# A change to a kernel

A Trainium2 kernel in raw Bass. Each change is traced through the code before it is run; then its result is given, and at the end why.

## The inputs

From the reference program:

~~~python
kernel_name = 'mk_xattn_ffn_d2_seqx_r4_bee8a3'
~~~

The reference program's inputs, by name, type and shape:

~~~text
x: float32 [16, 256, 256]
ctx_1024: float32 [16, 77, 256]
L0_ffn_gate_w: float32 [16, 256]
L0_ffn_gate_b: float32 [16]
L0_ffn_We1: float32 [16, 256, 128]
L0_ffn_be1: float32 [16, 128]
L0_ffn_We2: float32 [16, 128, 256]
L0_ffn_be2: float32 [16, 256]
L0_ffn_We3: float32 [16, 256, 128]
L0_ffn_be3: float32 [16, 128]
L0_ffn_ws1: float32 [256, 256]
L0_ffn_bs1: float32 [256]
L0_ffn_ws2: float32 [256, 256]
L0_ffn_bs2: float32 [256]
L0_ffn_ws3: float32 [256, 256]
L0_ffn_bs3: float32 [256]
L1_xattn_w_sim: float32 [768]
L1_xattn_b_sim: float32 [1]
L1_xattn_W_qv: float32 [1024, 256]
L1_xattn_b_qv: float32 [256]
L1_ffn_centroids: float32 [8, 256]
L1_ffn_ln_g: float32 [8, 256]
L1_ffn_ln_b: float32 [8, 256]
L1_ffn_w1: float32 [8, 1024, 256]
L1_ffn_b1: float32 [8, 1024]
L1_ffn_w2: float32 [8, 256, 1024]
L1_ffn_b2: float32 [8, 256]
~~~

## The kernel

This version passes the check below. Parts that the changes do not touch are left out, as marked.

~~~python
from contextlib import ExitStack
import numpy as np
import concourse.bass as bass
from concourse import mybir
ALU = mybir.AluOpType
ACT = mybir.ActivationFunctionType
AX = mybir.AxisListType
F32 = mybir.dt.float32
I32 = mybir.dt.int32
U32 = mybir.dt.uint32
P = 128
B, S, D = 16, 256, 256
C = 77
TOK = B * S
NT = TOK // P
TPB = S // P
KD = D // P
EPS = 1e-5
# ... lines 19 to 27 left out
C_ID, C_TRI, C_ONE, C_IOTA = 0, 128, 256, 384
# ... lines 29 to 38 left out
def flat3(ap):
    return ap.rearrange("p a k n -> p (a k) n")
def flat2(ap):
    return ap.rearrange("p a n -> p (a n)")
# ... lines 43 to 48 left out
U1 = 2
# ... lines 50 to 63 left out
        chain(dve.tensor_tensor(r["mask"], ohs[0], ohs[1], ALU.add))
# ... lines 65 to 81 left out
    for oh, slot in zip(ohs, slots):
# ... lines 83 to 89 left out
class Chain:
    def __init__(self, eng, sem, base=0):
        self.eng, self.sem, self.base, self.n = eng, sem, base, 0
    def __call__(self, ins):
        self.n += 1
        ins.then_inc(self.sem, 1)
        self.eng.wait_ge(self.sem, self.base + self.n)
# ... lines 97 to 99 left out
def build(nc, top, a, out):
    def sb(ctx, name, shape, dt=F32):
        return ctx.enter_context(nc.sbuf_tensor(name, shape, dt))
    def pb(ctx, name, shape, dt=F32):
        return ctx.enter_context(nc.psum_tensor(name, shape, dt))
    def sem(name):
        return top.enter_context(nc.semaphore(name))
    cst = sb(top, "cst", [P, C_WIDE])
    ident = cst[:, C_ID:C_ID + P]
    xres = sb(top, "xres", [P, NT, D])
    ctx_all = sb(top, "ctx_sb", [P, B, D])
    ctx_sb = ctx_all[0:C, :, :]
    mv = sb(top, "mv", [P, NT, 2])
    rstd = sb(top, "rstd", [P, NT])
    nmr = sb(top, "nmr", [P, NT])
    st6 = sb(top, "st6", [P, NT, 6])
    lnt = sb(top, "lnt", [P, 3, NT])
    rows = [sb(top, f"rows{g}", [P, 4, D]) for g in range(2)]
# ... lines 118 to 141 left out
    def norm_tile(dve, dst, t):
        return dve.tensor_scalar(dst, flat2(xres[:, bass.ds(t, 1), :]), rstd[:, bass.ds(t, 1)], nmr[:, bass.ds(t, 1)],
                                 ALU.mult, ALU.add)
    def rstd_steps(dve, chain, s_var, s_root):
        ve, t0, t1 = lnt[:, 0, :], lnt[:, 1, :], lnt[:, 2, :]
# ... lines 147 to 154 left out
    xs0 = nc.dram_tensor("xs0", [NTL0 * P, D], F32).ap()
    ys0 = nc.dram_tensor("ys0", [NTL0 * P, D], F32).ap()
    xs1 = nc.dram_tensor("xs1", [NTL1 * P, D], F32).ap()
    ys1 = nc.dram_tensor("ys1", [NTL1 * P, D], F32).ap()
# ... lines 159 to 161 left out
        for rows in (xs0, xs1):
# ... lines 163 to 177 left out
def phase_warp(nc, a, out_tok, k):
    sb, pb, sem = k["sb"], k["pb"], k["warp_sem"]
    cst, ident, xres, rstd, nmr, lnt, st6 = (k[n] for n in ("cst", "ident", "xres", "rstd", "nmr", "lnt", "st6"))
    x_tok, s_cst = k["x_tok"], k["s_cst"]
    with ExitStack() as ctx:
        ctx_sb = k["ctx_sb"]
        DSK = RPL * STEPS * WCOL
        RSK = (RPL + 1) * SKEW
        CH = (LANES - 1) * RPL * S
        arena = sb(ctx, "w_arena", [P, max(DSK + RSK, CH)])
# ... lines 188 to 203 left out
        xn = [k["rows"][u][:, 0:TPB, :] for u in range(2)]
        xT = [sb(ctx, f"w_xT{u}", [P, KD, S]) for u in range(2)]
# ... lines 206 to 222 left out
        s_ln, s_xnp, s_tp, s_xT, s_sq, s_dd, s_d2 = (sem("w_" + n) for n in ("ln", "xn", "tp", "xT", "sq", "dd", "d2"))
# ... lines 224 to 229 left out
        s_corner, s_st2 = k["sem"]("w_corner"), sem("w_st2")
# ... lines 231 to 286 left out
        def _(act):
# ... lines 288 to 295 left out
            def root(b, u, fresh=False):
# ... lines 297 to 312 left out
        def _(pe):
            pe.wait_ge(s_cst, 16)
            pe.wait_ge(c_in, 16)
            def turn(b, u, fresh=False):
                if not fresh:
                    pe.wait_ge(s_cTs, b - 1)
                pe.wait_ge(s_ctp, b + 1)
                for i in range(TPB):
                    for kb in range(KD):
                        ins = pe.transpose(tpx[u][:, kb, i * P:(i + 1) * P], xn[u][:, i, kb * P:(kb + 1) * P], ident)
                ins.then_inc(s_tp, 1)
                for kb in range(KD):
                    ins = pe.transpose(tpc[u][:, kb, 0:C], path[u][:, kb * P:(kb + 1) * P], ident[0:C, 0:C])
                ins.then_inc(s_cT, 1)
# ... lines 327 to 367 left out
        def _(dve):
# ... lines 369 to 376 left out
            def fetch(b, u):
                for i in range(TPB):
                    k["norm_tile"](dve, xn[u][:, i, :], b * TPB + i)
                dve.tensor_copy(path[u][:, :], flat2(ctx_sb[:, bass.ds(b, 1), :])).then_inc(s_ctp, 1)
            def turned(b, u):
                dve.wait_ge(s_tp, b + 1)
                dve.tensor_copy(xT[u][:, :, :], tpx[u][:, :, :]).then_inc(s_xT, 1)
                dve.wait_ge(s_cT, b + 1)
                dve.tensor_copy(cT[u][:, :, :], tpc[u][:, :, 0:C]).then_inc(s_cTs, 1)
# ... lines 386 to 414 left out
            mask = [max(q - 1, 0) for q in range(32)]
# ... lines 416 to 463 left out
            def stats(b):
                for i in range(TPB):
                    t = b * TPB + i
                    dve.bn_stats(flat2(st6[:, bass.ds(t, 1), :]), flat2(xres[:, bass.ds(t, 1), :])).then_inc(s_st2, 1)
# ... lines 468 to 482 left out
def phase_moe0(nc, a, out_tok, k):
    sb, pb, sem = k["sb"], k["pb"], k["sem"]
    cst, ident, xres, rstd, nmr, lnt = (k[n] for n in ("cst", "ident", "xres", "rstd", "nmr", "lnt"))
    xs, ys, rows, slots, wk = (k[n] for n in ("xs0", "ys0", "rows", "slots", "wk"))
    NE, G4 = E0, E0 // GRP
    NG = TOK // 512
    with ExitStack() as ctx:
        w13 = sb(ctx, "e_w13", [P, KD, NE, 2 * I0])
        w2 = sb(ctx, "e_w2", [P, NE, D])
        b13 = sb(ctx, "e_b13", [P, NE, 2 * I0])
        b2 = sb(ctx, "e_b2", [P, NE, D])
        ws1 = sb(ctx, "e_ws1", [P, KD, 2 * I0])
        ws3 = sb(ctx, "e_ws3", [P, KD, 2 * I0])
        ws2 = sb(ctx, "e_ws2", [P, KD, D])
        bs13 = sb(ctx, "e_bs13", [P, 2, KD])
        bs2 = sb(ctx, "e_bs2", [P, D])
        gw = sb(ctx, "e_gw", [P, KD, NE])
        gb = sb(ctx, "e_gb", [P, NE])
        xT = sb(ctx, "e_xT", [P, NG, KD * 512])
        xT4 = xT[:, :, :].rearrange("p g (k n) -> p g k n", k=KD)
        EARLY = 3
        xn = [rows[0][:, u, :] for u in range(4)]
# ... lines 505 to 511 stand in the diff
        xinT = [v.rearrange("p u (k n) -> p u k n", k=KD) for v in expert_buf(0, 1024)]
        yo, hb, sg, gT = expert_buf(2048, 1024), expert_buf(4096, 1024), expert_buf(6144, 512), expert_buf(7168, 512)
        big = [arena[:, 512 * i:512 * i + 512].rearrange("p (t e) -> p t e", e=NE) for i in range(6)]
        sr, scb, oh1, oh2, t3, mask = big[0], big[1], big[2], big[3], big[4], big[5]
        small = sb(ctx, "e_small", [P, 8, NT * G4])
# ... lines 517 to 519 left out
        r = {"totE": sr.rearrange("p t e -> p (t e)").rearrange("p (e t) -> p e t", e=NE), "t3": t3, "mask": mask,
             "cum": scb.rearrange("p t e -> p (t e)").rearrange("p (e t) -> p e t", e=NE), "sst": sb(ctx, "e_sst", [P, NE + 1])[:, :],
             "ti": sb(ctx, "e_ti", [P, NE], I32)[:, :], "red": small[:, 2, 0:NT],
             "cmp": arena[0:1, 0:NTL0 * NE].rearrange("p (t e) -> p t e", e=NE), "tsum": sb(ctx, "e_tsum", [1, NTL0])[:, :]}
        for i, n in enumerate(("cnt", "tl", "tend", "delta")):
            r[n] = small[:, 3 + i, 0:NE]
        bank = [pb(ctx, f"e_bank{u}", [P, 512]) for u in range(8)]
        w_in = [sem(f"e_w_in{i}") for i in range(5)]
        (s_st, s_var, s_root, s_dve, s_xn, s_tp, s_xT, s_xTall, s_gs, s_gate, s_exp, s_max, s_mask, s_rank, s_slot) = (
            sem("e_" + n) for n in ("st", "var", "root", "dve", "xn_s", "tp", "xT_s", "xTall", "gs", "gate", "exp", "max",
                                    "mask", "rank", "slot"))
        s_h1, s_si, s_h3, s_gsh, s_zp, s_z, s_row = (sem("e_" + n) for n in ("h1", "si", "h3", "gsh_s", "zp", "z", "row"))
        sct = [sem(f"e_sct{u}") for u in range(4)]
        x_in = [sem(f"e_x_in{g}") for g in range(2)]
        y_out = [sem(f"e_y_out{g}") for g in range(2)]
        s_xt, s_xe, s_hh, s_hb, s_sg, s_g, s_gt, s_ge, s_yp, s_yo = (
            sem("e_" + n) for n in ("xt", "xe", "hh", "hb_s", "sg_s", "g", "gt", "ge", "yp", "yo_s"))
        s_c0, s_gpool = sem("e_c0"), sem("e_gpool")
        NH = NTL0 // (2 * U0)
# ... lines 539 to 544 left out
        def _(sp):
            for old in k["old_sems"]:
                sp.sem_clear(old)
            sp.dma_start(gw[:, :, :], a["gate_w"]).then_inc(w_in[0], 16)
# ... lines 549 to 563 left out
            def load(h, g):
                sp.dma_start(rows[g][:, :, :], tiles(xs, h, g)).then_inc(x_in[g], 16)
# ... lines 566 to 568 left out
            def store(h, g):
                sp.wait_ge(s_yo, first(h, g) + U0)
                sp.dma_start(tiles(ys, h, g), yo[g]).then_inc(y_out[g], 16)
# ... lines 572 to 582 left out
            store(NH - 1, 0)
            store(NH - 1, 1)
            for g in range(2):
                sp.wait_ge(y_out[g], 16 * NH)
        @block.gpsimd
        def _(pool):
            with pool.Fori(0, EARLY) as g:
# ... lines 590 to 593 left out
            for t in range(NT):
                pool.wait_ge(s_row, t + 1)
                for i in range(K0):
                    pool.indirect_dma_start(out=xs, out_offset=bass.IndirectOffsetOnAxis(ap=slots[i][:, t:t + 1], axis=0),
                                            in_=xn[t % 4], in_offset=None).then_inc(sct[t % 4], 16)
        @block.scalar
# ... lines 600 to 610 stand in the diff
            with act.Fori(0, NG) as g:
                for i in range(KD):
                    act.wait_ge(s_h1, g * 4 + 2 * i + 1)
                    act.activation(ssh[i], bank[2 * i][:, :], ACT.Silu, bias=bs13[:, 0, i:i + 1]).then_inc(s_si, 1)
                    act.wait_ge(s_h1, g * 4 + 2 * i + 2)
                    act.activation(gsh[i], bank[2 * i + 1][:, :], ACT.Identity, bias=bs13[:, 1, i:i + 1]).then_inc(s_si, 1)
                for q in range(2):
                    act.wait_ge(s_zp, g * 2 + q + 1)
                    act.copy(flat2(xT[:, bass.ds(g, 1), q * 512:(q + 1) * 512]), bank[4 + q][:, :]).then_inc(s_z, 1)
            def turned_in(h, g):
                for u in range(U0):
                    act.wait_ge(s_xt, first(h, g) + u + 1)
                    act.copy(xinT[g][:, u, :, :], bank[4 * g + u][:, 0:D].rearrange("p (k n) -> p k n", k=KD)).then_inc(s_xe, 1)
# ... lines 624 to 627 left out
            def turned_gated(h, g):
                for u in range(U0):
                    act.wait_ge(s_gt, first(h, g) + u + 1)
                    act.copy(gT[g][:, u, :], bank[4 * g + u][:, 0:P]).then_inc(s_ge, 1)
# ... lines 632 to 636 left out
            silu(0, 0)
            half(0, 1, 0, 0)
            with act.Fori(1, NH) as h:
                half(h, 0, h - 1, 1)
                half(h, 1, h, 0)
            turned_gated(NH - 1, 1)
# ... lines 643 to 662 stand in the diff
                        for kb in range(KD):
                            ins = pe.matmul(bank[2 * i + j][:, :], w[:, kb, i * P:(i + 1) * P],
                                            flat2(flat2b(xT4[:, bass.ds(g, 1), kb:kb + 1, :])), start=(kb == 0), stop=(kb == KD - 1))
                        ins.then_inc(s_h1, 1)
                for q in range(4):
                    if q == 0 and not fresh:
                        pe.wait_ge(s_z, g * 2)
                    for i in range(KD):
                        pe.wait_ge(s_gated, (g_gated * 2) + i + 1)
                        ins = pe.matmul(bank[4 + q // 2][:, (q % 2) * D:(q % 2 + 1) * D], gsh[i][:, q * P:(q + 1) * P], ws2[:, i, :],
# ... lines 673 to 676 left out
            with pe.Fori(1, EARLY - 1) as g:
# ... lines 678 to 680 left out
            pe.matmul(bank[7][:, :], cst[:, C_ONE:C_ONE + P], mask.rearrange("p t e -> p (t e)"), start=True, stop=True).then_inc(s_rank, 1)
# ... lines 682 to 685 left out
            pe.wait_ge(s_z, 2 * NG)
            pe.wait_ge(s_slot, 1)
            pe.wait_ge(s_c0, 2 * NG)
# ... lines 689 to 703 left out
            def turn_gated(h, g):
                for u in range(U0):
                    pe.wait_ge(s_g, first(h, g) + u + 1)
                    pe.transpose(bank[4 * g + u][:, 0:P], sg[g][:, u, :], ident).then_inc(s_gt, 1)
            def out_rows(h, g, es):
                for u in range(U0):
                    pe.wait_ge(s_ge, first(h, g) + u + 1)
                    pe.matmul(bank[4 * g + u][:, D:2 * D], gT[g][:, u, :], flat2(w2[:, bass.ds(es[u], 1), :]), start=True, stop=True).then_inc(s_yp, 1)
# ... lines 712 to 722 left out
            with pe.Fori(1, NH) as h:
                es = half(h, 0, h - 1, 1)
                half(h, 1, h, 0, es)
            turn_gated(NH - 1, 1)
            out_rows(NH - 1, 1, experts(pe, NH - 1, 1))
        @block.vector
        def _(dve):
            chain = Chain(dve, s_dve)
# ... lines 731 to 747 stand in the diff
            dve.tensor_tensor(sr, sr, wide(mx), ALU.subtract).then_inc(s_max, 1)
            dve.wait_ge(s_exp, 1)
            chain(dve.tensor_reduce(mx, scb, AX.X, ALU.add))
            chain(dve.reciprocal(t1, mx))
            chain(dve.tensor_tensor(sr, scb, wide(t1), ALU.mult))
            chain(dve.tensor_tensor(scb, sr, gb[:, :].unsqueeze(1).to_broadcast([P, NT, NE]), ALU.add))
            v4 = scb.rearrange("p t (g e) -> p (t g) e", e=GRP)
            hi1, lo1, hi2, lo2, gs, gt = (small[:, i, :] for i in range(6))
# ... lines 756 to 759 left out
            chain(dve.tensor_tensor(gs, hi1, hi2, ALU.max))
# ... lines 761 to 763 left out
            chain(dve.tensor_tensor(gs, gs, gt, ALU.add))
# ... lines 765 to 786 left out
            def row(t):
                if t >= 4:
                    dve.wait_ge(sct[t % 4], 16 * K0 * (t // 4))
                k["norm_tile"](dve, xn[t % 4], t).then_inc(s_row, 1)
# ... lines 791 to 815 left out
            def biased(h, g, es):
                for u in range(U0):
                    dve.wait_ge(s_hh, first(h, g) + u + 1)
                    dve.tensor_tensor(hb[g][:, u, :], bank[4 * g + u][:, D:2 * D], flat2(b13[:, bass.ds(es[u], 1), :]), ALU.add).then_inc(s_hb, 1)
# ... lines 820 to 823 left out
            def results(h, g, es, fresh=False):
                if not fresh:
                    dve.wait_ge(y_out[g], h * 16)
                for u in range(U0):
                    dve.wait_ge(s_yp, first(h, g) + u + 1)
                    dve.tensor_tensor(yo[g][:, u, :], bank[4 * g + u][:, D:2 * D], flat2(b2[:, bass.ds(es[u], 1), :]), ALU.add).then_inc(s_yo, 1)
# ... lines 830 to 845 left out
def phase_xattn(nc, a, out_tok, k):
    sb, sem = k["sb"], k["sem"]
    pb = k["pb"]
    cst, ident, xres, st6, rows, slots, wk = (k[n] for n in ("cst", "ident", "xres", "st6", "rows", "slots", "wk"))
    ones = cst[:, C_ONE:C_ONE + P]
    TPP = 2 * TPB
    with ExitStack() as ctx:
# ... lines 853 to 866 left out
        gmx, erow, esum, battn, tmp = two("gmx", [1, 1]), two("erow", [1, S]), two("esum", [1, 2]), two("battn", [P, TPB]), two("tmp", [P, TPB, D])
        xn, hcT, hqT, prT, wp = (four(n, s) for n, s in (("xn", [P, TPB, D]), ("hcT", [P, KD, S]), ("hqT", [P, KD, S]),
# ... lines 869 to 872 left out
        gat = [sem(f"a_gat{u}") for u in range(4)]
# ... lines 874 to 877 left out
        NH = B // 4
# ... lines 879 to 888 left out
        def _(pool):
            for t in range(NT):
                if t >= 4:
                    pool.wait_ge(q["cb"], t - 3)
                for i in range(K0):
                    pool.indirect_dma_start(out=rows[i][:, t % 4, :], out_offset=None, in_=k["ys0"],
                                            in_offset=bass.IndirectOffsetOnAxis(ap=slots[i][:, t:t + 1], axis=0)
                                            ).then_inc(gat[t % 4], 16)
        @block.scalar
        def _(act):
            def root(p):
# ... lines 900 to 1034 left out
        def _(dve):
            CHAIN = 10
            def combine(p):
                for u in range(TPP):
                    t = p * TPP + u
                    xt = flat2(xres[:, bass.ds(t, 1), :])
                    dve.wait_ge(gat[u], 16 * K0 * (p + 1))
                    dve.scalar_tensor_tensor(xt, rows[0][:, u, :], wk[:, 0, bass.ds(t, 1)], xt, ALU.mult, ALU.add).then_inc(q["c0"], 1)
                for u in range(TPP):
                    t = p * TPP + u
                    xt = flat2(xres[:, bass.ds(t, 1), :])
                    dve.wait_ge(q["c0"], t + 1)
                    dve.scalar_tensor_tensor(xt, rows[1][:, u, :], wk[:, 1, bass.ds(t, 1)], xt, ALU.mult, ALU.add).then_inc(q["cb"], 1)
            def pair_stats(p):
                for u in range(TPP):
                    dve.bn_stats(st4[:, u, :], flat2(xres[:, bass.ds(p * TPP + u, 1), :])).then_inc(q["st"], 1)
            def variances(p):
                chain = Chain(dve, q["ln"], p * CHAIN)
                even, odd = st4[:, :, 0:3], st4[:, :, 3:6]
                dve.wait_ge(q["st"], p * TPP + TPP)
# ... lines 1055 to 1059 left out
                dve.tensor_tensor(ln[:, 4, :], ln[:, 1, :], ln[:, 2, :], ALU.add).then_inc(q["var"], 1)
            def normalise(p, g):
                chain = Chain(dve, q["ln"], p * CHAIN + 5)
                dve.wait_ge(q["root"], p + 1)
# ... lines 1064 to 1068 left out
                dve.scalar_tensor_tensor(ln[:, 8, :], ln[:, 0, :], -0.5, ln[:, 7, :], ALU.mult, ALU.mult).then_inc(q["nmr"], 1)
                dve.wait_ge(q["nmr"], p + 1)
                for u in range(2):
# ... lines 1072 to 1075 left out
                    ins.then_inc(q["xn"], 1)
            def finish(p, u):
                b = p * 2 + u
                dve.wait_ge(q["out"], b + 1)
                dve.tensor_tensor(tmp[u][:, :, :], O[u][:, :].rearrange("p (i d) -> p i d", i=TPB),
                                  bqv[:, :].unsqueeze(1).to_broadcast([P, TPB, D]), ALU.add).then_inc(q["tmp"], 1)
                dve.wait_ge(q["tmp"], b + 1)
                xb = xres[:, bass.ds(b * TPB, TPB), :]
                dve.tensor_tensor(xb, tmp[u][:, :, :], xb, ALU.add).then_inc(q["add"], 1)
            def final_stats(p, u):
                b = p * 2 + u
                for i in range(TPB):
                    dve.bn_stats(flat2(st6[:, bass.ds(b * TPB + i, 1), :]), flat2(xres[:, bass.ds(b * TPB + i, 1), :])).then_inc(q["fst"], 1)
            def half(p, g, before=None, settled=None, more=True):
# ... lines 1090 to 1101 left out
                for u in range(2):
# ... lines 1103 to 1105 left out
                    if more and u == 1:
                        dve.wait_ge(q["cb"], (p + 2) * TPP)
# ... lines 1108 to 1151 left out
            dve.wait_ge(q["cb"], TPP)
# ... lines 1153 to 1168 left out
def phase_moe1(nc, a, out_tok, k):
    sb, pb, sem = k["sb"], k["pb"], k["sem"]
    cst, ident, xres, rstd, nmr, lnt, st6, mv, w1 = (k[n] for n in ("cst", "ident", "xres", "rstd", "nmr", "lnt", "st6", "mv", "l1_w1"))
    xs, ys = k["xs1"], k["ys1"]
    NE = E1
    with ExitStack() as ctx:
        w2 = sb(ctx, "f_w2", [P, FB, NE, D])
        b1 = sb(ctx, "f_b1", [P, NE, FB])
        b2 = sb(ctx, "f_b2", [P, NE, D])
# ... lines 1178 to 1190 stand in the diff
        rs2, nm2 = sb(ctx, "f_rs2", [P, NT]), sb(ctx, "f_nm2", [P, NT])
        slot = sb(ctx, "f_slot", [P, NT], U32)
        etile = sb(ctx, "f_etile", [1, NTL1], I32)
        r = {"totE": big[3].rearrange("p t e -> p (t e)").rearrange("p (e t) -> p e t", e=NE), "t3": t3,
             "cum": big[4].rearrange("p t e -> p (t e)").rearrange("p (e t) -> p e t", e=NE), "sst": sb(ctx, "f_sst", [P, NE + 1])[:, :],
             "ti": sb(ctx, "f_ti", [P, NE], I32)[:, :], "red": sm[:, 3, :],
             "cmp": sb(ctx, "f_cmp", [1, NTL1, NE])[:, :, :], "tsum": sb(ctx, "f_tsum", [1, NTL1])[:, :]}
        for i, n in enumerate(("cnt", "tl", "tend", "delta")):
# ... lines 1199 to 1213 stand in the diff
        @block.sync
        def _(sp):
            sp.dma_start(cw[:, :, :], a["cw"]).then_inc(w_in[0], 16)
            for dst, name in ((b1[:, :, :], "b1"), (lgb[:, :, :], "lgb")):
                sp.dma_start(dst, a[name]).then_inc(w_in[1], 16)
            sp.dma_start(b2[:, :, :].rearrange("p e n -> p (e n)"), a["L1_ffn_b2"].rearrange("e n -> (e n)").partition_broadcast(P)).then_inc(w_in[1], 16)
# ... lines 1220 to 1225 left out
            def reload(h, u):
                sp.wait_ge(q["xt"], h * 2 + u - 1)
                load(h, u)
            def store(h, u):
                sp.wait_ge(q["yo"], h * 2 + u + 1)
                sp.dma_start(ys[bass.ds((h * 2 + u) * P, P), :], yo[u]).then_inc(y_out[u], 16)
# ... lines 1232 to 1241 left out
            store(NH - 2, 1)
            store(NH - 1, 0)
            store(NH - 1, 1)
            for t in range(0, NT, 4):
                sp.wait_ge(q["cb"], t + 4)
                sp.dma_start(out_tok[:, t:t + 4, :], xres[:, t:t + 4, :]).then_inc(s_res, 16)
            sp.wait_ge(s_res, 16 * NT // 4)
        @block.gpsimd
        def _(pool):
            pool.wait_ge(q["slot"], 1)
            for t in range(NT):
                pool.wait_ge(q["row"], t + 1)
                pool.indirect_dma_start(out=xs, out_offset=bass.IndirectOffsetOnAxis(ap=slot[:, t:t + 1], axis=0),
                                        in_=xn[t % 4], in_offset=None).then_inc(sct[t % 4], 16)
# ... lines 1256 to 1265 stand in the diff
            act.activation(lnt[:, 1, :], lnt[:, 0, :], ACT.Sqrt).then_inc(q["root"], 1)
            act.wait_ge(q["var2"], 1)
            act.activation(lnt[:, 1, :], lnt[:, 0, :], ACT.Sqrt).then_inc(q["root2"], 1)
            act.wait_ge(q["exp1"], 1)
            act.activation(alpha, top, ACT.Exp, scale=-1.0).then_inc(q["exp2"], 1)
            act.wait_ge(w_in[1], 16 * 7)
            act.wait_ge(q["slot"], 1)
            def turned_in(h, u, e):
                act.wait_ge(q["xt"], h * 2 + u + 1)
                for kb in range(KD):
                    act.activation(xT[u][:, kb, :], bank[4 * u + 2][:, kb * P:(kb + 1) * P], ACT.Identity,
                                   scale=flat2(lgb[:, bass.ds(e, 1), kb:kb + 1]), bias=flat2(lgb[:, bass.ds(e, 1), KD + kb:KD + kb + 1])).then_inc(q["xe"], 1)
            def inner(h, u):
                act.wait_ge(q["hh"], h * 2 + u + 1)
                act.copy(hs[u][:, 512:1024], bank[4 * u + 1][:, :]).then_inc(q["hs2"], 1)
            def rectified(h, u, e):
                act.wait_ge(q["t"], (h * 2 + u) * 2 + 2)
                for f in range(FB // 2, FB):
                    act.activation(hT[u][:, f, :], bank[4 * u + 3][:, (f - 4) * P:(f - 3) * P], ACT.Relu,
                                   bias=flat2(b1[:, bass.ds(e, 1), f:f + 1])).then_inc(q["ht2"], 1)
# ... lines 1286 to 1294 left out
            half(0, 1, 0, 0, e)
            with act.Fori(1, NH) as h:
                e = half(h, 0, h - 1, 1)
                half(h, 1, h, 0, e)
            rectified(NH - 1, 1, expert(act, NTL1 - 1))
# ... lines 1300 to 1316 stand in the diff
            pe.wait_ge(q["slot"], 1)
            pe.wait_ge(k["s_w1"], 16 * E1)
            pe.wait_ge(w_in[1], 16 * 7)
            def turn_in(h, u):
                pe.wait_ge(x_in[u], h * 16 + 16)
                for kb in range(KD):
                    ins = pe.transpose(bank[4 * u + 2][:, kb * P:(kb + 1) * P], xin[u][:, kb * P:(kb + 1) * P], ident)
                ins.then_inc(q["xt"], 1)
            def h1(h, u, e, fresh=False):
                if not fresh:
                    pe.wait_ge(q["yo"], h * 2 + u - 1)
                pe.wait_ge(q["xe"], (h * 2 + u + 1) * KD)
                for c in range(2):
                    for kb in range(KD):
                        ins = pe.matmul(bank[4 * u + c][:, :], xT[u][:, kb, :],
                                        flat2(flat2b(w1[:, kb:kb + 1, bass.ds(e, 1), c * 512:(c + 1) * 512])), start=(kb == 0), stop=(kb == KD - 1))
                ins.then_inc(q["hh"], 1)
            def turn_inner(h, u):
                pe.wait_ge(q["hs1"], h * 2 + u + 1)
                pe.wait_ge(q["hs2"], h * 2 + u + 1)
# ... lines 1337 to 1340 left out
            def out_rows(h, u, e):
                pe.wait_ge(q["ht1"], (h * 2 + u + 1) * (FB // 2))
                pe.wait_ge(q["ht2"], (h * 2 + u + 1) * (FB // 2))
                for f in range(FB):
                    ins = pe.matmul(bank[4 * u][:, 0:D], hT[u][:, f, :], flat2(flat2b(w2[:, f:f + 1, bass.ds(e, 1), :])), start=(f == 0), stop=(f == FB - 1))
                ins.then_inc(q["yp"], 1)
# ... lines 1347 to 1357 left out
            with pe.Fori(1, NH) as h:
                e = half(h, 0, h - 1, 1)
                half(h, 1, h, 0, e)
            turn_inner(NH - 1, 1)
            out_rows(NH - 1, 1, expert(pe, NTL1 - 1))
        @block.vector
        def _(dve):
            chain = Chain(dve, q["dve"])
# ... lines 1366 to 1390 stand in the diff
            chain(dve.tensor_tensor(tt, tt, t0, ALU.add))
# ... lines 1392 to 1399 stand in the diff
            dve.wait_ge(q["exp2"], 1)
            chain(dve.tensor_scalar(alpha, alpha, 1.0, None, ALU.add))
            chain(dve.reciprocal(alpha, alpha))
            assign_slots(dve, chain, r, (oh,), [slot[:, :]], etile[:, :], NE, NTL1,
# ... lines 1404 to 1413 stand in the diff
                dve.tensor_copy(hs[u][:, 0:512], bank[4 * u][:, :]).then_inc(q["hs1"], 1)
            def rectified(h, u, e):
                dve.wait_ge(q["t"], (h * 2 + u) * 2 + 1)
                for f in range(FB // 2):
                    dve.tensor_scalar(hT[u][:, f, :], bank[4 * u + 2][:, f * P:(f + 1) * P], flat2(b1[:, bass.ds(e, 1), f:f + 1]), 0.0,
                                      ALU.add, ALU.max).then_inc(q["ht1"], 1)
            def results(h, u, e, fresh=False):
                if not fresh:
                    dve.wait_ge(y_out[u], h * 16)
                dve.wait_ge(q["yp"], h * 2 + u + 1)
                dve.tensor_tensor(yo[u], bank[4 * u][:, 0:D], flat2(b2[:, bass.ds(e, 1), :]), ALU.add).then_inc(q["yo"], 1)
# ... lines 1425 to 1434 left out
            e = half(1, 0, 0, 1, fresh=True)
            half(1, 1, 1, 0, e)
            with dve.Fori(2, NH) as h:
                e = half(h, 0, h - 1, 1)
                half(h, 1, h, 0, e)
# ... lines 1440 to 1454 stand in the diff
        return m.reshape(-1, P, m.shape[-1]).transpose(1, 0, 2)
    we = np.concatenate([w["L0_ffn_We1"], w["L0_ffn_We3"]], axis=2)
    return {
        "gate_w": blocks(w["L0_ffn_gate_w"].T),
        "ws1": blocks(w["L0_ffn_ws1"]), "ws3": blocks(w["L0_ffn_ws3"]), "ws2": blocks(w["L0_ffn_ws2"]),
# ... lines 1460 to 1464 left out
        "wqv": w["L1_xattn_W_qv"].reshape(4, KD, P, D).transpose(2, 0, 1, 3),
        "cw": blocks(w["L1_ffn_centroids"].T),
        "l1_w1": w["L1_ffn_w1"].reshape(E1, F1, KD, P).transpose(3, 2, 0, 1),
        "l1_w2": w["L1_ffn_w2"].reshape(E1, D, FB, P).transpose(3, 2, 0, 1),
        "b1": w["L1_ffn_b1"].reshape(E1, FB, P).transpose(2, 0, 1),
        "lgb": np.concatenate([w["L1_ffn_ln_g"].reshape(E1, KD, P), w["L1_ffn_ln_b"].reshape(E1, KD, P)], axis=1).transpose(2, 0, 1),
        "b13": np.concatenate([w["L0_ffn_be1"], w["L0_ffn_be3"]], axis=1),
# ... lines 1472 to 1492 left out
~~~

## The check

Each version is built for the chip and then run in the instruction-level simulator with its race detector on. The run must end, and the outputs must be finite and agree with the reference within bounds. A version can fail by a data race, a semaphore race, a deadlock, NaN or inf, wrong values, a read of memory that it has not written, or a refusal by the build. The simulator fills memory that was never written with NaN and refuses most reads of bytes that still belong to an earlier tile.

## Change 1, to the kernel above

~~~diff
--- before.py
+++ after.py
@@ -505,7 +505,7 @@
         arena = sb(ctx, "e_arena", [P, 3072])
         shared_buf = [sb(ctx, f"e_sh{i}", [P, 1024]) for i in range(2)]
         gsh, ssh = ([buf[:, 512 * i:512 * i + 512] for i in range(KD)] for buf in shared_buf)
-        gate_xT = shared_buf[0][:, :].rearrange("p (u k n) -> p u k n", u=4, k=KD)
+        gate_xT = [buf[:, :].rearrange("p (c k n) -> p c k n", c=2, k=KD) for buf in shared_buf]
         def expert_buf(o, w):
             flat = xT[:, :, :].rearrange("p g n -> p (g n)")
             return [flat[:, o + w * g:o + w * (g + 1)].rearrange("p (u n) -> p u n", u=U0) for g in range(2)]
@@ -600,11 +600,12 @@
         def _(act):
             act.wait_ge(s_var, 1)
             act.activation(lnt[:, 1, :], lnt[:, 0, :], ACT.Sqrt).then_inc(s_root, 1)
-            with act.Fori(0, NG) as g:
-                for q in range(4):
-                    act.wait_ge(s_tp, g * 4 + q + 1)
-                    act.copy(flat3(xT4[:, bass.ds(g, 1), :, q * P:(q + 1) * P]),
-                             bank[q][:, 0:D].rearrange("p (k n) -> p k n", k=KD)).then_inc(s_xTall, 1)
+            with act.Fori(0, NG // 2) as h:
+                for u in range(2):
+                    for c in range(2):
+                        act.wait_ge(s_tp, h * 4 + u * 2 + c + 1)
+                        act.copy(flat3(xT4[:, bass.ds(h * 2 + u, 1), :, c * 256:(c + 1) * 256]),
+                                 bank[2 * u + c][:, :].rearrange("p (k n) -> p k n", k=KD)).then_inc(s_xTall, 1)
             act.wait_ge(s_max, 1)
             act.activation(scb, sr, ACT.Exp).then_inc(s_exp, 1)
             act.wait_ge(w_in[1], 64)
@@ -643,20 +644,41 @@
         @block.tensor
         def _(pe):
             pe.wait_ge(w_in[0], 32)
-            with pe.Fori(0, NT // 4) as h:
-                for q in range(4):
-                    pe.wait_ge(s_xn, h * 4 + q + 1)
+            def turn(g, u, fresh=False):
+                for c in range(2):
+                    if not fresh:
+                        pe.wait_ge(s_xTall, g * 2 + c - 3)
+                    pe.wait_ge(s_xn, g * 2 + c + 1)
+                    for i in range(2):
+                        for kb in range(KD):
+                            ins = pe.transpose(bank[2 * u + c][:, kb * 256 + i * P:kb * 256 + (i + 1) * P],
+                                               rows[u][:, 2 * c + i, kb * P:(kb + 1) * P], ident)
+                    ins.then_inc(s_tp, 1)
+            def scores(g, u, fresh=False):
+                if not fresh:
+                    pe.wait_ge(s_gate, g - 1)
+                pe.wait_ge(s_xT, g * 2 + 2)
+                for w in range(4):
                     for kb in range(KD):
-                        ins = pe.transpose(bank[q][:, kb * P:(kb + 1) * P], xn[q][:, kb * P:(kb + 1) * P], ident)
-                    ins.then_inc(s_tp, 1)
-                for q in range(4):
-                    pe.wait_ge(s_xT, h * 4 + q + 1)
-                    for kb in range(KD):
-                        ins = pe.matmul(bank[4 + q][:, 0:NE], gate_xT[:, q, kb, :], gw[:, kb, :], start=(kb == 0), stop=(kb == KD - 1))
-                    ins.then_inc(s_gs, 1)
+                        ins = pe.matmul(bank[6 + u][:, w * NE:(w + 1) * NE], gate_xT[u][:, w // 2, kb, (w % 2) * P:(w % 2 + 1) * P], gw[:, kb, :],
+                                        start=(kb == 0), stop=(kb == KD - 1))
+                ins.then_inc(s_gs, 1)
+            turn(0, 0, fresh=True)
+            turn(1, 1, fresh=True)
+            scores(0, 0, fresh=True)
+            turn(2, 0)
+            scores(1, 1, fresh=True)
+            turn(3, 1)
+            scores(2, 0)
+            with pe.Fori(2, NT // 8) as h:
+                turn(h * 2, 0)
+                scores(h * 2 - 1, 1)
+                turn(h * 2 + 1, 1)
+                scores(h * 2, 0)
+            scores(NT // 4 - 1, 1)
             pe.wait_ge(w_in[1], 64)
-            pe.wait_ge(s_xTall, NT)
-            pe.wait_ge(s_gate, NT)
+            pe.wait_ge(s_xTall, 2 * NG)
+            pe.wait_ge(s_gate, NG)
             def shared(g, s_gated, g_gated, fresh=False):
                 for i in range(KD):
                     for j, w in enumerate((ws1, ws3)):
@@ -731,17 +753,38 @@
             k["aggregate"](dve, s_st)
             k["rstd_steps"](dve, chain, s_var, s_root)
             dve.wait_ge(w_in[0], 32)
-            with dve.Fori(0, NT // 4) as h:
-                for q in range(4):
-                    k["norm_tile"](dve, xn[q], h * 4 + q).then_inc(s_xn, 1)
-                for q in range(4):
-                    dve.wait_ge(s_tp, h * 4 + q + 1)
-                    dve.wait_ge(s_xTall, h * 4 + q + 1)
-                    dve.tensor_copy(gate_xT[:, q, :, :], bank[q][:, 0:D].rearrange("p (k n) -> p k n", k=KD)).then_inc(s_xT, 1)
-                for q in range(4):
-                    dve.wait_ge(s_gs, h * 4 + q + 1)
-                    dve.tensor_copy(flat2(sr[:, bass.ds(h * 4 + q, 1), :]), bank[4 + q][:, 0:NE]).then_inc(s_gate, 1)
-            dve.wait_ge(s_gate, NT)
+            def normal(g, u):
+                for i in range(4):
+                    ins = k["norm_tile"](dve, rows[u][:, i, :], g * 4 + i)
+                    if i % 2 == 1:
+                        ins.then_inc(s_xn, 1)
+            def turned(g, u):
+                for c in range(2):
+                    dve.wait_ge(s_xTall, g * 2 + c + 1)
+                    dve.tensor_copy(gate_xT[u][:, c, :, :], flat3(xT4[:, bass.ds(g, 1), :, c * 256:(c + 1) * 256])).then_inc(s_xT, 1)
+            def scores(g, u):
+                dve.wait_ge(s_gs, g + 1)
+                dve.tensor_copy(sr[:, bass.ds(g * 4, 4), :], bank[6 + u][:, 0:4 * NE].rearrange("p (t e) -> p t e", e=NE)).then_inc(s_gate, 1)
+            normal(0, 0)
+            normal(1, 1)
+            turned(0, 0)
+            normal(2, 0)
+            turned(1, 1)
+            normal(3, 1)
+            scores(0, 0)
+            with dve.Fori(1, NT // 8 - 1) as h:
+                turned(h * 2, 0)
+                normal(h * 2 + 2, 0)
+                scores(h * 2 - 1, 1)
+                turned(h * 2 + 1, 1)
+                normal(h * 2 + 3, 1)
+                scores(h * 2, 0)
+            turned(NT // 4 - 2, 0)
+            scores(NT // 4 - 3, 1)
+            turned(NT // 4 - 1, 1)
+            scores(NT // 4 - 2, 0)
+            scores(NT // 4 - 1, 1)
+            dve.wait_ge(s_gate, NT // 4)
             def wide(ap, n=NE):
                 return ap.unsqueeze(2).to_broadcast([P, NT, n])
             chain(dve.tensor_reduce(mx, sr, AX.X, ALU.max))
@@ -1178,13 +1221,14 @@
         lgb = sb(ctx, "f_lgb", [P, NE, 2 * KD])
         cw = sb(ctx, "f_cw", [P, KD, NE])
         xn = [k["rows"][0][:, u, :] for u in range(4)]
-        xT = [sb(ctx, f"f_xT{u}", [P, KD, P]) for u in range(4)]
+        xT = [sb(ctx, f"f_xT{u}", [P, KD, P]) for u in range(U1)]
         arena = k["ctx_all"][:, :, :].rearrange("p b d -> p (b d)")
         hs = [arena[:, 1024 * u:1024 * u + 1024] for u in range(U1)]
         hT = [arena[:, 2048 + 1024 * u:3072 + 1024 * u].rearrange("p (f n) -> p f n", f=FB) for u in range(U1)]
         yo = [k["rows"][1][:, u, :] for u in range(U1)]
         big = [arena[:, 256 * i:256 * i + 256].rearrange("p (t e) -> p t e", e=NE) for i in range(5)]
         aff, oh, t3 = big[0], big[1], big[2]
+        gate_xT = [arena[:, 2048 + 1024 * u:3072 + 1024 * u].rearrange("p (c k n) -> p c k n", c=2, k=KD) for u in range(2)]
         em = sb(ctx, "f_em", [P, NE])
         sm = sb(ctx, "f_sm", [P, 8, NT])
         top, t1, alpha = sm[:, 0, :], sm[:, 1, :], sm[:, 2, :]
@@ -1199,15 +1243,16 @@
             r[n] = sm[:, 4 + i, 0:NE]
         bank = [pb(ctx, f"f_bank{u}", [P, 512]) for u in range(8)]
         w_in = [sem(f"f_w_in{i}") for i in range(2)]
-        names = ("st var root dve xn tp xT gs gate var2 root2 exp1 exp2 mask rank slot row xt xe hh hs1 hs2 t ht1 ht2 yp yo cb add").split()
+        names = ("st var root dve xn tp xT gs gate var2 root2 exp1 exp2 mask rank slot row plus xt xe hh hs1 hs2 t ht1 ht2 yp yo cb").split()
         q = {n: sem("f_" + n) for n in names}
         sct = [sem(f"f_sct{u}") for u in range(4)]
-        gat = [sem(f"f_gat{u}") for u in range(4)]
+        gat = [sem(f"f_gat{u}") for u in range(8)]
         x_in = [sem(f"f_x_in{u}") for u in range(U1)]
         y_out = [sem(f"f_y_out{u}") for u in range(U1)]
         s_res = sem("f_res")
         block = ctx.enter_context(nc.Block())
         xin = xn
+        gbuf = [k["rows"][u // 4][:, u % 4, :] for u in range(8)]
         NH = NTL1 // 2
         def expert(eng, n):
             return eng.value_load(etile[0:1, bass.ds(n, 1)], min_val=0, max_val=NE - 1)
@@ -1256,10 +1301,10 @@
             for u in range(U1):
                 pool.wait_ge(y_out[u], 16 * NH)
             for t in range(NT):
-                if t >= 4:
-                    pool.wait_ge(q["cb"], t - 3)
-                pool.indirect_dma_start(out=xn[t % 4], out_offset=None, in_=ys,
-                                        in_offset=bass.IndirectOffsetOnAxis(ap=slot[:, t:t + 1], axis=0)).then_inc(gat[t % 4], 16)
+                if t >= 8:
+                    pool.wait_ge(q["cb"], t - 7)
+                pool.indirect_dma_start(out=gbuf[t % 8], out_offset=None, in_=ys,
+                                        in_offset=bass.IndirectOffsetOnAxis(ap=slot[:, t:t + 1], axis=0)).then_inc(gat[t % 8], 16)
         @block.scalar
         def _(act):
             act.wait_ge(q["var"], 1)
@@ -1300,17 +1345,38 @@
         @block.tensor
         def _(pe):
             pe.wait_ge(w_in[0], 16)
-            with pe.Fori(0, NT // 4) as h:
-                for i in range(4):
-                    pe.wait_ge(q["xn"], h * 4 + i + 1)
+            def turn(g, u, fresh=False):
+                for c in range(2):
+                    if not fresh:
+                        pe.wait_ge(q["xT"], g * 2 + c - 3)
+                    pe.wait_ge(q["xn"], g * 2 + c + 1)
+                    for i in range(2):
+                        for kb in range(KD):
+                            ins = pe.transpose(bank[2 * u + c][:, kb * 256 + i * P:kb * 256 + (i + 1) * P],
+                                               k["rows"][u][:, 2 * c + i, kb * P:(kb + 1) * P], ident)
+                    ins.then_inc(q["tp"], 1)
+            def scores(g, u, fresh=False):
+                if not fresh:
+                    pe.wait_ge(q["gate"], g - 1)
+                pe.wait_ge(q["xT"], g * 2 + 2)
+                for w in range(4):
                     for kb in range(KD):
-                        ins = pe.transpose(bank[i][:, kb * P:(kb + 1) * P], xn[i][:, kb * P:(kb + 1) * P], ident)
-                    ins.then_inc(q["tp"], 1)
-                for i in range(4):
-                    pe.wait_ge(q["xT"], h * 4 + i + 1)
-                    for kb in range(KD):
-                        ins = pe.matmul(bank[4 + i][:, 0:NE], xT[i][:, kb, :], cw[:, kb, :], start=(kb == 0), stop=(kb == KD - 1))
-                    ins.then_inc(q["gs"], 1)
+                        ins = pe.matmul(bank[6 + u][:, w * NE:(w + 1) * NE], gate_xT[u][:, w // 2, kb, (w % 2) * P:(w % 2 + 1) * P], cw[:, kb, :],
+                                        start=(kb == 0), stop=(kb == KD - 1))
+                ins.then_inc(q["gs"], 1)
+            turn(0, 0, fresh=True)
+            turn(1, 1, fresh=True)
+            scores(0, 0, fresh=True)
+            turn(2, 0)
+            scores(1, 1, fresh=True)
+            turn(3, 1)
+            scores(2, 0)
+            with pe.Fori(2, NT // 8) as h:
+                turn(h * 2, 0)
+                scores(h * 2 - 1, 1)
+                turn(h * 2 + 1, 1)
+                scores(h * 2, 0)
+            scores(NT // 4 - 1, 1)
             pe.wait_ge(q["mask"], 1)
             pe.matmul(bank[6][:, 0:NT * NE], cst[:, C_TRI:C_TRI + P], oh.rearrange("p t e -> p (t e)"), start=True, stop=True)
             pe.matmul(bank[7][:, 0:NT * NE], cst[:, C_ONE:C_ONE + P], oh.rearrange("p t e -> p (t e)"), start=True, stop=True).then_inc(q["rank"], 1)
@@ -1366,25 +1432,44 @@
             k["aggregate"](dve, q["st"])
             k["rstd_steps"](dve, chain, q["var"], q["root"])
             dve.wait_ge(w_in[0], 16)
-            with dve.Fori(0, NT // 4) as h:
+            def normal(g, u):
                 for i in range(4):
-                    k["norm_tile"](dve, xn[i], h * 4 + i).then_inc(q["xn"], 1)
-                for i in range(4):
-                    dve.wait_ge(q["xn"], h * 4 + i + 1)
-                    dve.bn_stats(flat2(st6[:, bass.ds(h * 4 + i, 1), :]), xn[i]).then_inc(q["st"], 1)
-                for i in range(4):
-                    dve.wait_ge(q["tp"], h * 4 + i + 1)
-                    dve.tensor_copy(xT[i][:, :, :], bank[i][:, 0:D].rearrange("p (k n) -> p k n", k=KD)).then_inc(q["xT"], 1)
-                for i in range(4):
-                    dve.wait_ge(q["gs"], h * 4 + i + 1)
-                    dve.tensor_copy(flat2(aff[:, bass.ds(h * 4 + i, 1), :]), bank[4 + i][:, 0:NE]).then_inc(q["gate"], 1)
-            dve.wait_ge(q["gate"], NT)
-            dve.wait_ge(q["st"], 2 * NT)
-            for t in range(NT):
-                dve.bn_aggr(mv[:, t, :], st6[:, t, :]).then_inc(q["st"], 1)
-            dve.wait_ge(q["st"], 3 * NT)
-            ve, t0, tt = lnt[:, 0, :], lnt[:, 1, :], lnt[:, 2, :]
-            dve.tensor_scalar(ve, mv[:, :, 1], EPS, None, ALU.add).then_inc(q["var2"], 1)
+                    ins = k["norm_tile"](dve, k["rows"][u][:, i, :], g * 4 + i)
+                    if i % 2 == 1:
+                        ins.then_inc(q["xn"], 1)
+            def turned(g, u):
+                for c in range(2):
+                    dve.wait_ge(q["tp"], g * 2 + c + 1)
+                    dve.tensor_copy(gate_xT[u][:, c, :, :], bank[2 * u + c][:, :].rearrange("p (k n) -> p k n", k=KD)).then_inc(q["xT"], 1)
+            def scores(g, u):
+                dve.wait_ge(q["gs"], g + 1)
+                dve.tensor_copy(aff[:, bass.ds(g * 4, 4), :], bank[6 + u][:, 0:4 * NE].rearrange("p (t e) -> p t e", e=NE)).then_inc(q["gate"], 1)
+            normal(0, 0)
+            normal(1, 1)
+            turned(0, 0)
+            normal(2, 0)
+            turned(1, 1)
+            normal(3, 1)
+            scores(0, 0)
+            with dve.Fori(1, NT // 8 - 1) as h:
+                turned(h * 2, 0)
+                normal(h * 2 + 2, 0)
+                scores(h * 2 - 1, 1)
+                turned(h * 2 + 1, 1)
+                normal(h * 2 + 3, 1)
+                scores(h * 2, 0)
+            turned(NT // 4 - 2, 0)
+            scores(NT // 4 - 3, 1)
+            turned(NT // 4 - 1, 1)
+            scores(NT // 4 - 2, 0)
+            scores(NT // 4 - 1, 1)
+            dve.wait_ge(q["gate"], NT // 4)
+            ve, t0, tt, mean2 = lnt[:, 0, :], lnt[:, 1, :], lnt[:, 2, :], sm[:, 3, :]
+            chain(dve.tensor_tensor(ve, mv[:, :, 1], rstd[:, :], ALU.mult))
+            chain(dve.tensor_tensor(ve, ve, rstd[:, :], ALU.mult))
+            dve.tensor_scalar(ve, ve, EPS, None, ALU.add).then_inc(q["var2"], 1)
+            chain(dve.tensor_tensor(mean2, mv[:, :, 0], rstd[:, :], ALU.mult))
+            chain(dve.tensor_tensor(mean2, mean2, nmr[:, :], ALU.add))
             dve.wait_ge(q["root2"], 1)
             chain(dve.reciprocal(tt, t0))
             chain(dve.tensor_tensor(tt, ve, tt, ALU.mult))
@@ -1392,8 +1477,9 @@
             chain(dve.tensor_scalar(tt, tt, 0.5, None, ALU.mult))
             chain(dve.reciprocal(t0, tt))
             chain(dve.tensor_tensor(rs2[:, :], rstd[:, :], t0, ALU.mult))
-            chain(dve.tensor_tensor(tt, nmr[:, :], mv[:, :, 0], ALU.subtract))
+            chain(dve.tensor_tensor(tt, nmr[:, :], mean2, ALU.subtract))
             chain(dve.tensor_tensor(nm2[:, :], tt, t0, ALU.mult))
+            chain(dve.tensor_scalar(rstd[:, :], rstd[:, :], 1.0, None, ALU.add))
             chain(dve.tensor_scalar(em[:, :], cst[:, C_IOTA:C_IOTA + NE], float(-NE), None, ALU.add))
             pick_first_max(dve, chain, oh, top, aff, em[:, :], t3, t1, NE)
             dve.engine_nop().then_inc(q["exp1"], 1)
@@ -1404,10 +1490,16 @@
                          bank[6][:, 0:NT * NE].rearrange("p (t e) -> p t e", e=NE), bank[7][:, 0:NT * NE].rearrange("p (t e) -> p t e", e=NE),
                          cst, q["mask"], q["rank"])
             dve.engine_nop().then_inc(q["slot"], 1)
+            def plus_norm(t):
+                dve.wait_ge(q["row"], t + 1)
+                dve.tensor_scalar(xres[:, t, :], xres[:, t, :], rstd[:, t:t + 1], nmr[:, t:t + 1], ALU.mult, ALU.add).then_inc(q["plus"], 1)
             for t in range(NT):
                 if t >= 4:
                     dve.wait_ge(sct[t % 4], 16 * (t // 4))
                 dve.tensor_scalar(xn[t % 4], xres[:, t, :], rs2[:, t:t + 1], nm2[:, t:t + 1], ALU.mult, ALU.add).then_inc(q["row"], 1)
+                if t >= 1:
+                    plus_norm(t - 1)
+            plus_norm(NT - 1)
             dve.wait_ge(w_in[1], 16 * 7)
             def inner(h, u):
                 dve.wait_ge(q["hh"], h * 2 + u + 1)
@@ -1440,15 +1532,11 @@
             e = expert(dve, NTL1 - 1)
             rectified(NH - 1, 1, e)
             results(NH - 1, 1, e)
-            for u in range(U1):
-                dve.wait_ge(y_out[u], 16 * NH)
-            add = Chain(dve, q["add"])
+            dve.wait_ge(q["plus"], NT)
             for t in range(NT):
-                xt, tmp = xres[:, t, :], yo[t % 2]
-                add(dve.tensor_scalar(tmp, xt, rstd[:, t:t + 1], nmr[:, t:t + 1], ALU.mult, ALU.add))
-                add(dve.tensor_tensor(xt, xt, tmp, ALU.add))
-                dve.wait_ge(gat[t % 4], 16 * (t // 4 + 1))
-                dve.scalar_tensor_tensor(xt, xn[t % 4], alpha[:, t:t + 1], xt, ALU.mult, ALU.add).then_inc(q["cb"], 1)
+                xt = xres[:, t, :]
+                dve.wait_ge(gat[t % 8], 16 * (t // 8 + 1))
+                dve.scalar_tensor_tensor(xt, gbuf[t % 8], alpha[:, t:t + 1], xt, ALU.mult, ALU.add).then_inc(q["cb"], 1)
 def lay_out(inputs):
     w = {n: np.asarray(v) for n, v in inputs.items()}
     def blocks(m):
~~~

### Trace

1. The hunks in order.
   - moe0 buffers: `gate_xT` becomes two views, one over each `shared_buf`, shaped [P, 2, 2, 256].
   - moe0 ACT: four copies per trip from `bank[2u+c]` (512 wide) into `xT4`; `s_tp` and `s_xTall` now count 16 each.
   - moe0 PE: `turn`/`scores` pipeline over banks 0-3 and 6-7; closing waits are `s_xTall` 2*NG and `s_gate` NG.
   - moe0 DVE: `normal`/`turned`/`scores`; `rows[1]` joins `rows[0]`.
   - moe1 buffers: `xT` has 2 slots, and `gate_xT` lies on `arena` columns 2048-4095.
   - moe1 names: `plus` in, `add` out, `gat` 4 to 8, and `gbuf` over both `rows`.
   - moe1 Pool: gathers are eight deep.
   - moe1 PE and DVE: the same pipeline; the second statistics come from `mv`, `rstd` and `nmr`; `rstd` gains 1.
   - moe1 DVE: `plus_norm` updates `xres` in place, and the final loop is one instruction per tile.

2. Constants: NT = 32, NG = 8, KD = 2. The arena holds six `big` views of 512, so NE = 16 in moe0. In moe1 `big` is 256, so NE = 8.

3. moe0 shapes. PE writes `bank[2*u+c][:, kb*256+i*P ...]`, so a bank is (k, 256) with two tiles side by side. ACT reads it as "p (k n)" with k = 2, n = 256, and writes `flat3(xT4[..., c*256:(c+1)*256])`, also [P, 2, 256]. Tile 2c+i of group g lands at column (2c+i)*128, as the old `q*P` gave. `turned` copies the same shape into `gate_xT[u][:, c, :, :]`. PE then takes `[:, w // 2, kb, (w % 2) * P ...]`, which is tile w. Layout agrees.

4. moe0 counts, first trips. DVE runs normal 0 and 1, giving `s_xn` = 4. PE runs turn 0 and 1, giving `s_tp` = 4. ACT at h=0 waits for 1, 2, 3, 4 and raises `s_xTall` to 4. DVE turned(0) waits for 2 and sets `s_xT` to 2; then come normal(2), turned(1), normal(3).
   PE scores(0) needs `s_xT` 2. turn(2,0) needs `s_xTall` 1 and 2, and `s_xn` 5 and 6. scores(1) needs `s_xT` 4, and turn(3) needs `s_xn` 8. scores(2) needs `s_gate` 1 and `s_xT` 6.
   DVE scores(0) needs only `s_gs` 1, then DVE h=1 begins with turned(2), giving `s_xT` 6. No cycle.

5. Middle trip. PE h=2: turn(4) wants `s_xTall` 5, 6 and `s_xn` 9, 10; normal(4) sits in DVE h=1. scores(3) wants `s_gate` 2, set by DVE scores(1) in h=1, and `s_xT` 8. turn(5) wants normal(5). scores(4) wants `s_gate` 3 and `s_xT` 10, from DVE scores(2) and turned(4), which do not wait on it. DVE h=2 ends at scores(4).

6. Last trip. PE h=3: turn(6), scores(5) with `s_gate` 4 and `s_xT` 12, turn(7), scores(6); then scores(7) with `s_gate` 6 and `s_xT` 16. DVE: turned(6), scores(5), turned(7), scores(6), scores(7). Each DVE wait names a PE step, or ACT's copy behind one, whose inputs come from an earlier DVE step. The finals are `s_gate` 8 = NG = NT//4 and `s_xTall` 16 = 2*NG.

7. Can `normal(g+2, u)` overwrite `rows[u]` under the transposes? moe0's `turned` no longer waits for `s_tp`. It waits for `s_xTall` 2g+2, which ACT posts only after `s_tp` 2g+2. Both halves are covered, so the chain through ACT closes it.

8. Can `turned(g)` overwrite `gate_xT[u]` while PE scores(g-2) reads it? Before turned(2) stands DVE scores(0), waiting for `s_gs` 1. Before turned(3) stands scores(1), and before turned(6) stands scores(4). Each is the right index.

9. Is an increment on every second `norm_tile` sound? `ins.then_inc(s_xn, 1)` covers two DVE instructions. The Trainium skill's VectorE page says that a next op does not normally start until the pipe empties but that one that is not held starts earlier, and its DRAIN warning is about same-engine reads. The reader here is PE, behind the later increment on a strict FIFO engine. `fetch` in the warp hands two norms to PE behind one later DVE increment in the same form, and the simulator accepts that pattern.

10. PSUM. scores puts four groups in one bank, each with `start=(kb == 0)`. The Trainium skill's PSUM page says `first_mm` clears bits over the bank, not data, and harms only a group still open. Each w finishes both kb before the next w starts, so no partial sum is lost. Bank 6+u is rewritten only after `s_gate` g-1, that is, after the DVE read of g-2. Banks 0-3 are rewritten only after `s_xTall` 2g+c-3, the ACT read of the same bank two groups earlier. No two engines meet in a bank.

11. Does `gate_xT[1]` collide with `ssh`? `shared_buf[1]` is `ssh`. ACT writes it after `s_h1`, which PE raises after `pe.wait_ge(s_gate, NG)`. scores(7) is finished by then. Closed.

12. `rows[0]` is next written by `row(t)`, after `s_gate` 8; closed. The loads into `rows[1]` are gated in left-out lines, but they read `xs`, which scatters of later rows fill.

13. moe1 pipeline. The step order is that of steps 4-6, with DVE itself evacuating: `turned` waits for `tp` 2g+c+1 and raises `xT`, and PE's bank reuse waits for `xT` 2g+c-3. `normal` follows `turned` of the same slot, so `tp` protects `rows`. `gate_xT` spans 2048 to 4095, inside 16*256 = 4096 columns; `big` ends at 1280. `hT` on the same bytes is written only after `slot` and the later `t`. Closed.

14. moe1 statistics. The variance of x*rstd+nmr is var*rstd²; its mean is mean*rstd+nmr. The code forms `ve` = var*rstd*rstd+EPS and `mean2`, then `nm2` from `nmr - mean2`. That matches what bn_stats on the normalised tile gave. `mv` now keeps the first aggregate, because the second bn_aggr is gone. `sm[:, 3, :]` is also `red`, but `assign_slots` runs after the last use of `mean2`. The RAWs among these steps go through `chain` or, behind ACT's root, through the wait for `root2`, and ACT's root follows `var2`.

15. `rstd` + 1 comes after `rs2` has read it, and is chained. x*(rstd+1)+nmr equals x plus the norm, which the old two-step gave. The printed later reader is `plus_norm` alone.

16. Does `plus_norm(t)` destroy x before the row is made? It waits for `row` t+1, which is raised by the instruction reading `xres[:, t, :]`. At t=31 the call after the loop waits for 32. `plus` reaches 32 and the final loop waits for NT. Pool's scatter reads `xn`, not `xres`. Closed.

17. Gathers. Tile t uses `gbuf[t%8]` and `gat[t%8]`. Tile 8 waits for `cb` 1, tile 31 for 24: the previous holder, tile t-8, is combined. DVE waits for 16*(t//8+1), the last being 64 on `gat[7]`. Only one gather is in flight per semaphore. `rows[1][:, 0:2]` is `yo`; Pool first waits for `y_out[u]` 16*NH, so the stores have read it. The removed DVE wait on `y_out` guarded `tmp = yo`, which no longer exists.

18. Semaphores. The net is +4: `plus` replaces `add`, and `gat` grows by four. The limit is the 256 on the core, of which some are reserved; moe0 prints 47 and moe1 now has 48. The other phases are partly left out and `old_sems` shows some recycling, so the total cannot be formed. SBUF shrinks, since two `xT` slots go.

19. Forecast. Every added wait has a matching increment, and every reused slot is guarded. The riskiest new access is `normal` rewriting `rows[u]` in moe0 without an `s_tp` wait, closed by `dve.wait_ge(s_xTall, g * 2 + c + 1)`. The remaining doubt is the semaphore total and stale counts in left-out lines. The version is expected to pass.

Verdict before the run: it passes the check (chance of passing: 86 in 100).

### Result

The version passed the check.

## Why change 1 passed

A near version failed with a data race:

~~~text
PsumBankConflict: PSUM bank conflict (core 0): Activation READ(e_bank0) and the earlier DVE READ(e_bank0) both use PSUM bank 0, partitions 0-31, and nothing orders them: the earlier instruction is DVE instruction #632 and engine Activation is only synchronized with DVE instructions through #625.
Prior Instruction I-3215 : DVE TensorCopy wait:S[e_tp]>=1 out=[dt.float32@e_sh0_set:[[1024, 128], [1, 512]]] in=[dt.float32@e_bank0_set:[[512, 128], [1, 512]]]  update:S[e_xT_s]++1
Current Instruction I-1884 : ACT TensorCopy out=[dt.float32@e_xT_set:R[Activation_tmp_1891][[8192, 128], [512, 2], [1, 256]]] in=[dt.float32@e_bank0_set:[[512, 128], [1, 512]]]  update:S[e_xTall]++1
~~~

From that version to this one:

~~~diff
--- before.py
+++ after.py
@@ -649,5 +649,4 @@
                     if not fresh:
                         pe.wait_ge(s_xTall, g * 2 + c - 3)
-                        pe.wait_ge(s_xT, g * 2 + c - 3)
                     pe.wait_ge(s_xn, g * 2 + c + 1)
                     for i in range(2):
@@ -762,6 +761,6 @@
             def turned(g, u):
                 for c in range(2):
-                    dve.wait_ge(s_tp, g * 2 + c + 1)
-                    dve.tensor_copy(gate_xT[u][:, c, :, :], bank[2 * u + c][:, :].rearrange("p (k n) -> p k n", k=KD)).then_inc(s_xT, 1)
+                    dve.wait_ge(s_xTall, g * 2 + c + 1)
+                    dve.tensor_copy(gate_xT[u][:, c, :, :], flat3(xT4[:, bass.ds(g, 1), :, c * 256:(c + 1) * 256])).then_inc(s_xT, 1)
             def scores(g, u):
                 dve.wait_ge(s_gs, g + 1)
~~~

In moe0 the transposes leave each group in `bank[2 * u + c]`, and two copies are needed, into `xT4` and `gate_xT`. The easy break is letting both engines read the bank. Here only ACT does. DVE waits `dve.wait_ge(s_xTall, g * 2 + c + 1)` and copies from SBUF, `flat3(xT4[:, bass.ds(g, 1), :, c * 256:(c + 1) * 256])`. That wait orders DVE behind ACT's write, and through ACT's `s_tp` wait behind the transposes that read `rows[u]`.

The near version had DVE wait on `s_tp` and read `bank[2 * u + c]`. ACT's copy waits on `s_tp` too, so both could start on the same increment. The message names the pair: DVE TensorCopy #632 into `e_sh0_set`, and ACT's copy into `e_xT_set`, both reading bank 0; ACT is ordered with DVE only through #625, likely the first `s_xn` increment. The rule comes from the message, and the PSUM page agrees: two engines on one bank and quadrant collide, reads against reads included.

The near version's `pe.wait_ge(s_xT, g * 2 + c - 3)` guarded the bank against that DVE read, so it could go with it. The original kernel also read the bank from DVE, but waited `dve.wait_ge(s_xTall, h * 4 + q + 1)` first. In moe1's gate pipeline DVE alone empties the banks.

The trace in hindsight. The forecast was right. Step 10 decided it: banks 0 to 3 are released by `s_xTall`, ACT's read, and "No two engines meet in a bank". Step 7 closed the related overwrite of `rows[u]` through the same wait, and step 19 named that line. Step 10 did not spell out that two mere reads would also conflict, which is what the near version met. Recounted: 16 increments of `s_xTall`, 8 of `s_gate`, 47 and 48 printed semaphores, `gat` ending at 64. Step 18's total and step 12's loads into `rows[1]` rested on left-out lines; step 9 leaned on the simulator accepting a similar pattern. For the checker, the result settles the semaphore doubt and that one; it does not settle the chip's side of step 9.

To carry over. When a change makes one PSUM result feed copies on two engines, check that the second engine waits on the first engine's copy rather than on the producer alone, because two reads of one bank and quadrant conflict as well.
